# Tidying pass over the fused two-layer kernel: tile-count names, unused helper and semaphore, and the PE's ordering against the fp16 identity cast

A Trainium2 kernel in raw Bass, reviewed for correctness before it was run.

## The reference

~~~python
import numpy as np
import jax
import jax.numpy as jnp
def _softmax(x, axis=-1):
    return jax.nn.softmax(x, axis=axis)
def _gelu(x):
    return jax.nn.gelu(x, approximate=True)
def _silu(x):
    return jax.nn.silu(x)
def _sigmoid(x):
    return jax.nn.sigmoid(x)
def _layernorm(x, axis=-1, eps=1e-05):
    m = jnp.mean(x, axis=axis, keepdims=True)
    v = jnp.var(x, axis=axis, keepdims=True)
    return (x - m) / jnp.sqrt(v + eps)
def _scatter_add(tgt, idx, src, axis=0):
    return tgt.at[idx].add(src)
def _segment_sum(src, seg, n):
    return jax.ops.segment_sum(src, seg, n)
kernel_name = 'mk_adaln_ffn_d2_seqx_r4_058f0b'
def setup_inputs(seed: int=0):
    np.random.seed(seed)
    _w = jnp.asarray
    def _rec_inputs():
        import jax
        import jax.numpy as jnp
        _rk = jax.random.key(seed)
        x = -0.000125 + 0.9999 * jax.random.normal(jax.random.fold_in(_rk, 1), (32, 64, 1024), jnp.float32)
        _lenS = 64 - jax.random.randint(jax.random.fold_in(_rk, 7), (32,), 0, max(1, 64 // 4) + 1, jnp.int32)
        _lenS2 = 64 - jax.random.randint(jax.random.fold_in(_rk, 8), (32,), 0, max(1, 64 // 4) + 1, jnp.int32)
        itok_B_0_7 = jax.random.randint(jax.random.fold_in(_rk, 11), (32,), 0, 8, jnp.int32)
        itok_B_78_3631 = jax.random.randint(jax.random.fold_in(_rk, 12), (32,), 78, 908, jnp.int32)
        return (x, itok_B_0_7, itok_B_78_3631)
    x, itok_B_0_7, itok_B_78_3631 = _rec_inputs()
    def _L0_cond_setup():
        import jax, jax.numpy as jnp
        import numpy as np
        TOP_K = 2
        LANG_BIAS = 5.0
        SCALING = 32.0 / 16.0
        LANGUAGE_PAD_ID = -1
        key = jax.random.key(seed)
        ks = jax.random.split(key, 6)
        B, T, D, O, E, R = (4, 512, 1024, 1024, 8, 16)
        x = jax.random.normal(ks[0], (B, T, D), dtype=jnp.float32)
        language_ids = jax.random.randint(ks[1], (B,), 0, E).astype(jnp.int64)
        W = jax.random.normal(ks[2], (O, D), dtype=jnp.float32) * (1.0 / np.sqrt(D))
        Wr = jax.random.normal(ks[3], (E, D), dtype=jnp.float32) * (1.0 / np.sqrt(D))
        A = jax.random.normal(ks[4], (E, R, D), dtype=jnp.float32) * (1.0 / np.sqrt(D))
        Bm = jax.random.normal(ks[5], (O, R), dtype=jnp.float32) * 0.0
        Bm = jnp.broadcast_to(Bm, (E, O, R)) + jax.random.normal(ks[5], (E, O, R), dtype=jnp.float32) * 0.02
        return {'x': x, 'language_ids': language_ids, 'W': W, 'Wr': Wr, 'A': A, 'B': Bm}
    _L0_cond_all = _L0_cond_setup()
    _L0_cond_in = {k: v for k, v in _L0_cond_all.items() if k in ('W', 'Wr', 'A', 'B')}
    del _L0_cond_all
    def _L0_ffn_setup():
        import jax, jax.numpy as jnp
        import numpy as np
        HID, BOT, RDIM, NSLOT, K, VB = (1024, 64, 48, 256, 8, 64)
        TAU_LOW, TAU_HIGH, EARLY_EXIT = (0.5, 2.0, 0.05)
        def _uncertainty(h, Wu1, bu1, Wu2, bu2):
            var = jnp.var(h, axis=-1)
            log_var = jnp.log1p(var)
            norm_var = log_var / (jnp.mean(log_var) + 1e-06)
            learned = (jax.nn.gelu(h @ Wu1.T + bu1) @ Wu2.T + bu2)[..., 0]
            return jnp.clip(norm_var * 0.5 + jax.nn.sigmoid(learned) * 2.5, 0.0, 5.0)
        key = jax.random.key(seed)
        ks = jax.random.split(key, 12)
        B, S = (2, 512)
        return {'hidden_states': jax.random.normal(ks[0], (B, S, HID), dtype=jnp.float32), 'Wq': jax.random.normal(ks[1], (BOT, HID), dtype=jnp.float32) / np.sqrt(HID), 'Wr': jax.random.normal(ks[2], (RDIM, BOT), dtype=jnp.float32) / np.sqrt(BOT), 'aux_keys': jax.random.normal(ks[3], (NSLOT, BOT), dtype=jnp.float32) * 0.01, 'aux_values': jax.random.normal(ks[4], (NSLOT, HID), dtype=jnp.float32) * 0.02, 'Wvd': jax.random.normal(ks[5], (VB, HID), dtype=jnp.float32) * 0.1 / np.sqrt(HID), 'Wvu': jax.random.normal(ks[6], (HID, VB), dtype=jnp.float32) * 0.1 / np.sqrt(VB), 'Wu1': jax.random.normal(ks[7], (HID // 4, HID), dtype=jnp.float32) / np.sqrt(HID), 'bu1': jnp.zeros((HID // 4,), dtype=jnp.float32), 'Wu2': jax.random.normal(ks[8], (1, HID // 4), dtype=jnp.float32) * 0.01, 'bu2': jnp.zeros((1,), dtype=jnp.float32), 'gate_w1': jnp.float32(0.5), 'gate_bias': jnp.float32(-1.0), 'log_rel': jnp.zeros((NSLOT,), dtype=jnp.float32)}
    _L0_ffn_all = _L0_ffn_setup()
    _L0_ffn_in = {k: v for k, v in _L0_ffn_all.items() if k in ('Wq', 'Wr', 'aux_keys', 'aux_values', 'Wvd', 'Wvu', 'Wu1', 'bu1', 'Wu2', 'bu2', 'gate_w1', 'gate_bias', 'log_rel')}
    del _L0_ffn_all
    def _L1_cond_setup():
        import math
        import jax, jax.numpy as jnp
        import numpy as np
        B, H, N, L = (16, 64, 64, 1024)
        DT_MIN, DT_MAX = (0.001, 0.1)
        def _get_kernel(log_dt, C, log_A_real, A_imag, length):
            dt = jnp.exp(log_dt)
            Cc = C[..., 0] + 1j * C[..., 1]
            A = -jnp.exp(log_A_real) + 1j * A_imag
            dtA = A * dt[:, None]
            Ct = Cc * (jnp.exp(dtA) - 1.0) / A
            P = dtA[:, :, None] * jnp.arange(length, dtype=jnp.float32)
            K = 2.0 * jnp.einsum('hn,hnl->hl', Ct, jnp.exp(P)).real
            return K
        key = jax.random.key(seed)
        ks = jax.random.split(key, 5)
        u = jax.random.normal(ks[0], (B, H, L), dtype=jnp.float32)
        log_dt = jax.random.uniform(ks[1], (H,), dtype=jnp.float32) * (math.log(DT_MAX) - math.log(DT_MIN)) + math.log(DT_MIN)
        C = jax.random.normal(ks[2], (H, N, 2), dtype=jnp.float32)
        log_A_real = jnp.log(0.5 * jnp.ones((H, N), dtype=jnp.float32))
        A_imag = math.pi * jnp.broadcast_to(jnp.arange(N, dtype=jnp.float32), (H, N))
        D = jax.random.normal(ks[3], (H,), dtype=jnp.float32)
        length = jax.random.randint(ks[4], (B,), 1, L + 1, dtype=jnp.int32)
        return {'u': u, 'log_dt': log_dt, 'C': C, 'log_A_real': log_A_real, 'A_imag': A_imag, 'D': D, 'length': length}
    _L1_cond_all = _L1_cond_setup()
    _L1_cond_in = {k: v for k, v in _L1_cond_all.items() if k in ('log_dt', 'C', 'log_A_real', 'A_imag', 'D')}
    del _L1_cond_all
    def _L1_ffn_setup():
        import jax, jax.numpy as jnp
        import numpy as np
        DIM = 1024
        INTER = 3584
        SPARSITY = 64
        RANK = 16
        key = jax.random.key(seed)
        ks = jax.random.split(key, 5)
        B, T = (64, 1)
        x = jax.random.normal(ks[0], (B, T, DIM), dtype=jnp.float32)
        c1_w = jax.random.normal(ks[1], (RANK, DIM), dtype=jnp.float32) * (1.0 / np.sqrt(DIM))
        c2_w = jax.random.normal(ks[2], (INTER, RANK), dtype=jnp.float32) * (1.0 / np.sqrt(RANK))
        w1 = jax.random.normal(ks[3], (INTER, DIM), dtype=jnp.float32) * (1.0 / np.sqrt(DIM))
        w2t = jax.random.normal(ks[4], (INTER, DIM), dtype=jnp.float32) * (1.0 / np.sqrt(INTER))
        return {'x': x, 'c1_w': c1_w, 'c2_w': c2_w, 'w1': w1, 'w2t': w2t}
    _L1_ffn_all = _L1_ffn_setup()
    _L1_ffn_in = {k: v for k, v in _L1_ffn_all.items() if k in ('c1_w', 'c2_w', 'w1', 'w2t')}
    del _L1_ffn_all
    return {'x': x, 'itok_B_0_7': itok_B_0_7, 'itok_B_78_3631': itok_B_78_3631, 'L0_cond_W': _L0_cond_in['W'], 'L0_cond_Wr': _L0_cond_in['Wr'], 'L0_cond_A': _L0_cond_in['A'], 'L0_cond_B': _L0_cond_in['B'], 'L0_ffn_Wq': _L0_ffn_in['Wq'], 'L0_ffn_Wr': _L0_ffn_in['Wr'], 'L0_ffn_aux_keys': _L0_ffn_in['aux_keys'], 'L0_ffn_aux_values': _L0_ffn_in['aux_values'], 'L0_ffn_Wvd': _L0_ffn_in['Wvd'], 'L0_ffn_Wvu': _L0_ffn_in['Wvu'], 'L0_ffn_Wu1': _L0_ffn_in['Wu1'], 'L0_ffn_bu1': _L0_ffn_in['bu1'], 'L0_ffn_Wu2': _L0_ffn_in['Wu2'], 'L0_ffn_bu2': _L0_ffn_in['bu2'], 'L0_ffn_gate_w1': _L0_ffn_in['gate_w1'], 'L0_ffn_gate_bias': _L0_ffn_in['gate_bias'], 'L0_ffn_log_rel': _L0_ffn_in['log_rel'], 'L1_cond_log_dt': _L1_cond_in['log_dt'], 'L1_cond_C': _L1_cond_in['C'], 'L1_cond_log_A_real': _L1_cond_in['log_A_real'], 'L1_cond_A_imag': _L1_cond_in['A_imag'], 'L1_cond_D': _L1_cond_in['D'], 'L1_ffn_c1_w': _L1_ffn_in['c1_w'], 'L1_ffn_c2_w': _L1_ffn_in['c2_w'], 'L1_ffn_w1': _L1_ffn_in['w1'], 'L1_ffn_w2t': _L1_ffn_in['w2t']}
def reference(x, itok_B_0_7, itok_B_78_3631, L0_cond_W, L0_cond_Wr, L0_cond_A, L0_cond_B, L0_ffn_Wq, L0_ffn_Wr, L0_ffn_aux_keys, L0_ffn_aux_values, L0_ffn_Wvd, L0_ffn_Wvu, L0_ffn_Wu1, L0_ffn_bu1, L0_ffn_Wu2, L0_ffn_bu2, L0_ffn_gate_w1, L0_ffn_gate_bias, L0_ffn_log_rel, L1_cond_log_dt, L1_cond_C, L1_cond_log_A_real, L1_cond_A_imag, L1_cond_D, L1_ffn_c1_w, L1_ffn_c2_w, L1_ffn_w1, L1_ffn_w2t):
    import jax
    import jax.numpy as jnp
    def _L0_cond_ref(x, language_ids, W, Wr, A, B):
        import jax, jax.numpy as jnp
        import numpy as np
        TOP_K = 2
        LANG_BIAS = 5.0
        SCALING = 32.0 / 16.0
        LANGUAGE_PAD_ID = -1
        base = jnp.einsum('btd,od->bto', x, W)
        E = Wr.shape[0]
        logits = jnp.einsum('btd,ed->bte', x.astype(jnp.float32), Wr.astype(jnp.float32))
        expert_targets = language_ids
        valid = expert_targets >= 0
        tgt = jnp.where(valid, expert_targets, 0)
        bias = jax.nn.one_hot(tgt, E, dtype=logits.dtype) * LANG_BIAS
        bias = jnp.where(valid[:, None], bias, 0.0)
        logits = logits + bias[:, None, :]
        topw, topi = jax.lax.top_k(logits, TOP_K)
        weights = jax.nn.softmax(topw, axis=-1)
        gates = jnp.sum(jax.nn.one_hot(topi, E, dtype=weights.dtype) * weights[..., None], axis=-2)
        gates = gates.astype(x.dtype)
        h = jnp.einsum('btd,erd->bter', x, A)
        lora_out = jnp.einsum('bter,bte,eor->bto', h, gates, B)
        return base + SCALING * lora_out
    def _L0_ffn_ref(hidden_states, Wq, Wr, aux_keys, aux_values, Wvd, Wvu, Wu1, bu1, Wu2, bu2, gate_w1, gate_bias, log_rel):
        import jax, jax.numpy as jnp
        import numpy as np
        HID, BOT, RDIM, NSLOT, K, VB = (1024, 64, 48, 256, 8, 64)
        TAU_LOW, TAU_HIGH, EARLY_EXIT = (0.5, 2.0, 0.05)
        def _uncertainty(h, Wu1, bu1, Wu2, bu2):
            var = jnp.var(h, axis=-1)
            log_var = jnp.log1p(var)
            norm_var = log_var / (jnp.mean(log_var) + 1e-06)
            learned = (jax.nn.gelu(h @ Wu1.T + bu1) @ Wu2.T + bu2)[..., 0]
            return jnp.clip(norm_var * 0.5 + jax.nn.sigmoid(learned) * 2.5, 0.0, 5.0)
        query = hidden_states @ Wq.T
        rq = query @ Wr.T
        rk = aux_keys @ Wr.T
        router_scores = jnp.einsum('bsr,nr->bsn', rq, rk) / np.sqrt(RDIM) + log_rel
        top_scores, top_idx = jax.lax.top_k(router_scores, K)
        sel_keys = aux_keys[top_idx]
        attn = jnp.einsum('bsd,bskd->bsk', query, sel_keys) / np.sqrt(BOT) + log_rel[top_idx]
        w = jax.nn.softmax(attn, axis=-1)
        sel_vals = aux_values[top_idx]
        aux_out = jnp.einsum('bsk,bskh->bsh', w, sel_vals)
        aux_out = aux_out @ Wvd.T @ Wvu.T
        u = _uncertainty(hidden_states, Wu1, bu1, Wu2, bu2)
        u_norm = jnp.clip((u - TAU_LOW) / (TAU_HIGH - TAU_LOW), 0.0, 1.0)
        gate = jax.nn.sigmoid(gate_w1 * u_norm + gate_bias)
        gate = jnp.where(gate < EARLY_EXIT, 0.0, gate)
        return hidden_states + gate[..., None] * aux_out
    def _L1_cond_ref(u, log_dt, C, log_A_real, A_imag, D, length):
        import math
        import jax, jax.numpy as jnp
        import numpy as np
        B, H, N, L = (16, 64, 64, 1024)
        DT_MIN, DT_MAX = (0.001, 0.1)
        def _get_kernel(log_dt, C, log_A_real, A_imag, length):
            dt = jnp.exp(log_dt)
            Cc = C[..., 0] + 1j * C[..., 1]
            A = -jnp.exp(log_A_real) + 1j * A_imag
            dtA = A * dt[:, None]
            Ct = Cc * (jnp.exp(dtA) - 1.0) / A
            P = dtA[:, :, None] * jnp.arange(length, dtype=jnp.float32)
            K = 2.0 * jnp.einsum('hn,hnl->hl', Ct, jnp.exp(P)).real
            return K
        Bq, Hq, Lq = u.shape
        K = _get_kernel(log_dt, C, log_A_real, A_imag, Lq)
        n = 2 * Lq
        kf = jnp.fft.rfft(K, n=n)
        uf = jnp.fft.rfft(u, n=n)
        y = jnp.fft.irfft(uf * kf[None], n=n)[..., :Lq]
        y = y + u * D[:, None]
        mask = (jnp.arange(Lq)[None, :] < length[:, None]).astype(u.dtype)
        return y * mask[:, None, :]
    def _L1_ffn_ref(x, c1_w, c2_w, w1, w2t):
        import jax, jax.numpy as jnp
        import numpy as np
        DIM = 1024
        INTER = 3584
        SPARSITY = 64
        RANK = 16
        B, T, M = x.shape
        xf = x.reshape(B * T, M)
        inter = xf @ c1_w.T @ c2_w.T
        n_blocks = INTER // SPARSITY
        blk = inter.reshape(B * T, n_blocks, SPARSITY)
        idx = jnp.argmax(blk, axis=-1) + jnp.arange(0, INTER, SPARSITY)
        w1_g = w1[idx]
        w2_g = w2t[idx]
        h = jax.nn.relu(jnp.einsum('bkm,bm->bk', w1_g, xf))
        out = jnp.einsum('bk,bkm->bm', h, w2_g)
        return out.reshape(B, T, M)
    x = x + _L0_ffn_ref(_L0_cond_ref(x, itok_B_0_7, L0_cond_W, L0_cond_Wr, L0_cond_A, L0_cond_B), L0_ffn_Wq, L0_ffn_Wr, L0_ffn_aux_keys, L0_ffn_aux_values, L0_ffn_Wvd, L0_ffn_Wvu, L0_ffn_Wu1, L0_ffn_bu1, L0_ffn_Wu2, L0_ffn_bu2, L0_ffn_gate_w1, L0_ffn_gate_bias, L0_ffn_log_rel)
    x = x + _L1_ffn_ref(_L1_cond_ref(x, L1_cond_log_dt, L1_cond_C, L1_cond_log_A_real, L1_cond_A_imag, L1_cond_D, itok_B_78_3631), L1_ffn_c1_w, L1_ffn_c2_w, L1_ffn_w1, L1_ffn_w2t)
    return x
_drawn_inputs = setup_inputs
def setup_inputs(seed=0):
    import zlib
    import numpy as np
    out = dict(_drawn_inputs(seed))
    spreads = {'L0_ffn_bu1': (0.0, 2.0),
     'L0_ffn_log_rel': (0.0, 2.0),
     'L1_cond_log_A_real': (-0.6931471824645996, 0.2)}
    factors = {'L0_cond_Wr': 3.689,
     'L0_ffn_Wq': 25.155,
     'L0_ffn_Wr': 27.846,
     'L0_ffn_aux_keys': 25.744,
     'L0_ffn_aux_values': 24.628,
     'L0_ffn_Wvd': 24.662,
     'L0_ffn_Wvu': 25.156,
     'L0_ffn_Wu1': 64.0,
     'L0_ffn_Wu2': 64.0}
    for name, (base, spread) in spreads.items():
        noise = np.random.default_rng([zlib.crc32(name.encode()), seed]).standard_normal(out[name].shape)
        drawn = base * np.exp(spread * noise) if base else spread * noise
        out[name] = jnp.asarray(drawn.astype(out[name].dtype))
    for name, factor in factors.items():
        out[name] = (out[name] * factor).astype(out[name].dtype)
    return out
~~~

## The kernel before

This version passed the check below.

Parts that the change does not touch are left out, as marked.

~~~python
from contextlib import ExitStack
import numpy as np
import concourse.bass as bass
from concourse import mybir
F32 = mybir.dt.float32
F16 = mybir.dt.float16
I32 = mybir.dt.int32
ALU = mybir.AluOpType
ACT = mybir.ActivationFunctionType
AX_X = mybir.AxisListType.X
P = 128
B, H, L = 32, 64, 1024
TOK = B * H
KT = L // P
GT = 512
NG = TOK // GT
TPG = GT // P
BPT = P // H
BPG = GT // H
HPG = H // NG
NE, RK = 8, 16
BOT, RD, NS = 64, 48, 256
UH = 256
SN = 64
TA, TB = 32, 32
RANK, INTER, BLK = 16, 3584, 64
IT = INTER // P
CI = 4
NC = IT // CI
RING = 6
BODY = 3
PAIR = 2 * P
STEP = 2
NT = TOK // P
SPC = NT // STEP
ST = STEP * P
OP = KT // 2
KROWS = L + P
RB = 32
C1R = 80
S_W = 64.0
S_R = 16.0
TWO_PI = 6.283185
LN2_HI, LN2_LO = 0.693359375, -2.12194440e-4
MAGIC = 12582912.0
BIG = 1.0e30
C_TB, C_TA, C_POS, C_EXP, C_PHA, C_PHB, C_SGN, C_ONE, C_E64, C_ID = 0, 32, 64, 72, 80, 81, 82, 83, 84, 85
C_N = C_ID + P
K_REL = C_N
K_SCAL = K_REL + NS
K_BU1, K_WU2 = K_SCAL + 3, K_SCAL + 5
K_MODE = K_WU2 + 2
K_N = K_MODE + 5 * H
def shape_constants():
# ... lines 55 to 57 left out
    c[:, C_POS:C_POS + KT] = np.arange(KT)[None] * P + np.arange(P)[::-1, None]
    c[:, C_EXP:C_EXP + NE] = np.arange(NE)
    c[:SN, C_PHA] = 0.25
    c[SN:, C_PHB] = 0.25
# ... lines 62 to 85 left out
def build(nc, xB, WT, WrT, AT, BT, WqT, Wr, Wr2T, keysT, valuesT, WvdT, WvuT, Wu1T, packed, Dh, c1P, c2T, w1L, w2, ids,
          lens, out):
    with ExitStack() as ctx:
        def sem(name):
            return ctx.enter_context(nc.semaphore(name))
        OUT = ctx.enter_context(nc.sbuf_tensor("OUT", [P, B, KT, H], F32))
        OUTF = OUT[:, :, :, :].rearrange("p b k h -> p (b k h)")
        OUTV = OUT[:, :, :, :].rearrange("p b k h -> p k b h")
        XF = ctx.enter_context(nc.sbuf_tensor("XF", [P, KT * TOK], F32))
        WORDS = 20440
        AR = ctx.enter_context(nc.sbuf_tensor("AR", [P, WORDS], F32))
        PS = ctx.enter_context(nc.psum_tensor("PS", [P, 8, 512], F32))
        PSH = PS[:, :, :].bitcast(F16)
        kp = nc.dram_tensor("taps", (2, H, KROWS), F16).ap()
        xr = Arena(XF, KT * TOK)
        Wsp = [xr.take([KT, L], F16) for _ in range(2)]
        xsp = [xr.take([KT, GT], F16) for _ in range(2)]
        hsp = [xr.take([KT, GT], F16) for _ in range(2)]
        assert xr.at == KT * TOK
        xr = Arena(XF, KT * TOK)
        fsp = [xr.take([KT, TOK], F16) for _ in range(2)]
        perm_i = AR[:, WORDS - B:WORDS].bitcast(I32)
        len_s = AR[:, WORDS - 2 * B:WORDS - B]
        a = Arena(AR, WORDS - 2 * B)
        cst = a.take([K_N])
        lrel = cst[:, K_REL:K_REL + NS]
        scal, bu1s, wu2s = cst[:, K_SCAL:K_SCAL + 3], cst[:, K_BU1:K_BU1 + 2], cst[:, K_WU2:K_WU2 + 2]
        stage = [a.take([L]) for _ in range(4)]
        e_g = stage[0].rearrange("p (t n) -> p t n", t=TPG)
        eT = stage[1].rearrange("p (n t) -> p n t", n=2)
        z_at = a.at - 2 * L
        z_all = AR[:, z_at:z_at + TOK]
        zsp = stage[0].bitcast(F16).rearrange("p (g t) -> p g t", g=NG)
        u1_at = a.at
        U1 = [a.take([KT, UH], F16) for _ in range(2)]
        Asp = [a.take([KT, P], F16) for _ in range(2)]
        Bsp = [a.take([L], F16) for _ in range(2)]
        Qsp = [a.take([KT, BOT + 1], F16) for _ in range(2)]
        Rsp = [a.take([KT, NE], F16) for _ in range(2)]
        h32 = a.take([2, GT])
        sq = a.take([GT])
        acc = a.take([GT])
        ones = sq[:, 0:P]
        gl = a.take([2, GT])
        Gx, gTs = gl[:, 0, :], gl[:, 1, :]
        hg32 = a.take([GT])
        kf = hg32[0:TA, :].rearrange("p (h b) -> p h b", h=HPG)
        hgsp = [a.take([GT], F16) for _ in range(2)]
        ksp = [a.take([HPG, TB], F16, TA) for _ in range(2)]
        qT = a.take([GT])
        MK = a.take([2 * NS])
        AV = a.take([2, 2 * BOT])
        SA = a.take([2 * NS])
        tm = a.take([NS])
        ph = [a.take([HPG, TB]) for _ in range(3)]
        mg = [a.take([HPG, TB]) for _ in range(2)]
        small = a.take([15, H])
        gts = a.take([7, TPG * NE])
        gs = a.take([6, TPG])
        st = a.take([3, TOK // P])
        seall = a.take([TOK // P])
        nm = a.take([2])
        v8 = a.take([8])
        gate = a.take([12, NT])
        b5 = gate[:, 0:NE, :].rearrange("p a b -> p (a b)").rearrange("p (t e) -> p t e", t=NT)
        zpad = gate[:, NE:12, :].rearrange("p a b -> p (a b)").bitcast(F16)
        ids_f = tm[:, NT:2 * NT]
        nkf = tm[:, 6 * NT:8 * NT].rearrange("p (a t) -> p a t", a=2)
        nk_i = tm[:, 8 * NT:9 * NT].bitcast(I32)
        row_i = tm[0:B, 160:160 + B + 2].bitcast(I32)
        row_f = sq[0:B, 0:B + 2]
        row_key, own_key = sq[0:B, 40:40 + B], sq[0:B, 72:73]
        longer, at_place = sq[0:B, 80:80 + B], sq[0:B, 112:112 + B]
        rank = sq[0:B, 73:74]
        spread = acc[0:B, 0:3 * P].rearrange("p (a c) -> p a c", a=3)
        Dall = a.take([H], F32, TA)
        c = Arena(AR, WORDS)
        c.at = u1_at
        wvu32 = c.take([L])
        wvu = [c.take([L], F16) for _ in range(2)]
        ident = cst[:, C_ID:C_ID + P]
        diag = [x.rearrange("p (t c) -> p t c", t=TPG) for x in (gl[:, 0, :], gl[:, 1, :], MK, SA)]
        modes = cst[:, K_MODE:K_N].rearrange("p (a h) -> p a h", a=5)
        logs, exps = modes[:, 0:2, :], small[:, 0:2, :]
        dt_s, are_s = exps[:, 0, :], exps[:, 1, :]
        aim_s, cr_s, ci_s = (modes[:, i, :] for i in range(2, 5))
        R_s, th_s, s1_s, s2_s = (small[:, i, :] for i in range(2, 6))
        t_ = [small[:, 6 + i, :] for i in range(9)]
# ... lines 174 to 178 left out
        msp = [f.take([2, CI, ST], F16) for _ in range(2)]
        a1s = f.take([TOK], F16, C1R)
        c2s = f.take([INTER], F16, C1R)
        mk_at = f.at
# ... lines 183 to 231 left out
        s_qT = sem("query_in_sbuf")
        s_u = sem("uncertainty_hidden_ready")
        s_gl = sem("gelu_done")
        s_sc = sem("scores_ready")
        s_scr = sem("scores_read")
        s_t = sem("attention_masked")
        s_e = sem("attention_exp_done")
        s_st = sem("token_sums_ready")
        s_str = sem("token_sums_read")
        s_rexp = sem("state_exp_small")
        s_dsm = sem("state_reciprocal")
        s_ph = sem("state_phases_ready")
        s_phd = sem("state_waves_done")
        s_L = sem("state_factors_ready")
        s_k = sem("taps_ready")
        s_kc = sem("taps_split")
        s_kst = sem("taps_stored")
        s_pz = sem("tap_zeros_made")
        s_dve = sem("vector_step")
        s_pool = sem("pool_step")
        s_one = sem("query_ones_set")
        s_wvu = sem("Wvu_loaded")
        s_var = sem("variance_ready")
        s_lv = sem("log_variance_ready")
        s_lvs = sem("log_variance_sums_ready")
        s_un = sem("uncertainty_ready")
        s_sg = sem("gate_sigmoid_ready")
        s_gate = sem("gate_ready")
        s_ulp = sem("x1_lo_made_by_gpsimd")
        s_idf = sem("identity_cast")
        s_bm = sem("block_max_ready")
        s_out = sem("out_stored")
        s_gsum = sem("log_var_summed")
        s_eT = sem("attention_turned")
        s_eTs = sem("attention_turned_in_sbuf")
        s_dg = sem("gates_on_diagonal")
        s_gb = sem("gates_spread_over_partitions")
        s_zg = sem("memory_gated")
        s_zh = sem("memory_hi_made")
        s_zl = sem("memory_lo_made")
        s_wh = sem("Wvu_hi_made")
        s_wl = sem("Wvu_lo_made")
        s_z = sem("memory_read")
        s_zc = sem("memory_reading_copied")
        s_aux = sem("memory_out_ready")
        s_x1 = sem("x1_ready")
        s_uh = sem("x1_hi_made")
        s_ul = sem("x1_lo_made")
        s_lenl = sem("lengths_loaded")
        s_ym = sem("length_mask_made")
        s_tp = [sem(f"toeplitz{i}_loaded") for i in range(4)]
        s_cv = sem("head_convolved")
        s_y = sem("y_masked")
        s_yh = sem("y_hi_made")
        s_yl = sem("y_lo_made")
# ... lines 287 to 303 left out
        START = 4
        from_start = [s_str, s_scr, s_hev, s_kc, s_gl, s_oadd, s_sq, s_x1, s_y, s_yh, s_yl, s_a1l, s_oa, s_o, s_e]
        pieces = [
            (Rsp[0], Rsp[1], WrT.rearrange("(k p) e -> p k e", p=P), [KT, NE], S_R),
            (Asp[0], Asp[1], AT.rearrange("(k p) e -> p k e", p=P), [KT, P], S_W),
        ]
# ... lines 310 to 318 left out
        NPC = len(pieces)
        N_A = 2
        X_AT = N_A + 4
        XP = KT // 2
        BANK0 = [2, 3, 5, 6, 7, 2, 3, 2]
        WIDE = 5
        X1_BANK = [4, 6, 7]
        DVE_LO = (2, 5)
# ... lines 327 to 329 left out
        RINGED = [n for n in range(NPC) if not N_A <= n < N_A + KT]
        STAGES = 4
# ... lines 332 to 334 left out
            if N_A <= n < N_A + KT:
                return OUTF[:, KT * GT + (n - N_A) * L:KT * GT + (n - N_A + 1) * L]
            s = stage[stage_of(n)][:, 0:int(np.prod(shape))]
            return s.rearrange("p (a b) -> p a b", a=shape[0]) if len(shape) == 2 else s
        def arrived(eng, n):
            if N_A <= n < N_A + KT:
                eng.wait_ge(s_wt[n - N_A], 16)
            else:
                eng.wait_ge(s_stage[stage_of(n)], 16 * (RINGED.index(n) // STAGES + 1))
        def head_of(x, h, n):
            v = x.rearrange("p k (b h) -> p k h b", h=H)
            return v[:, :, bass.ds(h, n), :] if n > 1 else v[:, :, bass.ds(h, 1), :].rearrange("p k c b -> p k (c b)")
        def batches(g):
            return bass.ds(g * BPG, BPG)
        def by_batch(x):
            return x.rearrange("p (b h) -> p b h", h=H) if len(x.shape) == 2 else x.rearrange("p k (b h) -> p k b h", h=H)
        def tok(g):
            return bass.ds(g * GT, GT)
        small_loads = [(cst, packed), (Dall[TA - 1:TA, :], Dh)]
        small_loads += [(row_i[:, 0:B], lens.partition_broadcast(B)), (row_i[:, B:B + 1], lens.unsqueeze(1)),
                        (row_i[:, B + 1:B + 2], ids.unsqueeze(1))]
        vT, spare = [OUTF[:, (NG - 1) * KT * GT + i * KT * NS:(NG - 1) * KT * GT + (i + 1) * KT * NS]
                     .rearrange("p (k n) -> p k n", k=KT) for i in range(2)]
        fold_keys, fold_rk = spare[0:BOT, 0, :], spare[0:RD, 1, :]
        fold_wr, fold_wr2 = spare[0:RD, 2, 0:BOT], spare[0:BOT, 3, 0:RD]
        vdT = [spare[:, 4 + k // 4, BOT * (k % 4):BOT * (k % 4) + BOT] for k in range(KT)]
        NSM = len(small_loads)
        small_loads += [(fold_wr, Wr), (fold_wr2, Wr2T), (fold_keys, keysT), (vT, valuesT.rearrange("(k p) n -> p k n", p=P))]
        small_loads += [(spare[:, 4 + i, :].rearrange("p (k e) -> p k e", k=4),
                         WvdT.rearrange("(k p) e -> p k e", p=P)[:, 4 * i:4 * i + 4, :]) for i in range(2)]
        NSF = len(small_loads)
        w1v = w1L.rearrange("t p c -> (t p) c")
        def w1_source(pair, q):
            return w1v[bass.ds(pair * P, P), q * 512:q * 512 + 512]
        def w2_source(it, half):
            return w2[bass.ds(it * P, P), half * 512:half * 512 + 512]
        def as4(x):
            return x.rearrange("p (k i) -> p k i", k=4)
        N_C1, N_W1, N_C2, N_W2 = 2, 2 + 2 * CI, 2 + 2 * CI + 8, 2 + 2 * CI + 8 + 6
        CPC = INTER // 8
        W1_SLOTS = [(0, 1), (0, 2), (1, 2)]
        W1_EARLY = [1, 0, 0]
        def chunk_pieces(s, phase, last=False):
            def w1_pair(which):
                slot = W1_SLOTS[(phase + 1) % BODY][which]
                return [(1, w1_source((s + 1) * (CI // 2) + which, q), slot * KT * PAIR + q * 512) for q in range(4)]
            def w2_half(c, tile, half):
                slot = (CI * (phase + c) + tile) % RING
                return (2, w2_source((s + c) * CI + tile, half), slot * L + half * 512)
            own = [w2_half(0, 2, 1), w2_half(0, 3, 1)]
            if last:
                return own
            early = W1_EARLY[phase]
            return (own + w1_pair(early)
                    + [w2_half(1, t, h) for t in range(2) for h in range(2)]
                    + w1_pair(1 - early) + [w2_half(1, 2, 0), w2_half(1, 3, 0)])
        def first(n):
            return isinstance(n, int) and n == 0
        w2_first = [(0, 0), (0, 1), (1, 0), (1, 1), (2, 0), (3, 0)]
        PPC = 16
        AT_STEP = [((0, 1), (), (), ()), ((), (), (2,), (3,)), ((), (), (4,), (5,)), ((), (), (6,), (7,)),
                   ((), (), (8,), (9,)), ((), (), (), ()), ((), (10,), (11,), (12, 13)), ((), (), (), (14, 15))]
        def w1_flat(part):
            return w1r[part].rearrange("p a b c -> p (a b c)")
        def ring_slot(part, ring, at):
            flat = w1_flat(part) if ring == 1 else w2r[part].rearrange("p a b -> p (a b)")
            return flat[:, at:at + 512]
        POOL_DEN, POOL_HALF = 31, 34
        PREV = 5
        KST_FIRST, KST_GROUP = 32, 32 * HPG
# ... lines 405 to 409 left out
        def _(sp):
# ... lines 411 to 416 left out
            for n, (hi, lo, src, shape, _) in enumerate(pieces):
                if n == X_AT:
# ... lines 419 to 421 left out
                    most_tiles = nc.values_load_multi_w_load_instructions(
                        nk_i[0:1, NT - 1:NT], engines=(mybir.EngineType.SP,), min_val=2, max_val=KT)[1][0]
                if n in RINGED and RINGED.index(n) >= STAGES:
                    before = RINGED[RINGED.index(n) - STAGES]
# ... lines 426 to 428 left out
                if n == N_A - 1:
                    for dst, fold_src in small_loads[NSM:]:
                        sp.dma_start(dst, fold_src, allow_slow_non_contiguous=True).then_inc(s_fold, 16)
            sp.wait_ge(s_pz, 2)
# ... lines 433 to 519 left out
        def _(pe):
# ... lines 521 to 530 left out
            def fold():
                pe.wait_ge(s_fold, 16 * (NSF - NSM))
                pe.matmul(PS[0:RD, 4, 0:NS], fold_wr2, fold_keys, start=True, stop=True).then_inc(s_pre, 1)
                for n in range(2):
                    for k in range(KT):
                        mm = pe.matmul(PS[:, 4, NS + BOT * n:NS + BOT * n + BOT], vT[:, k, n * P:n * P + P], vdT[k],
                                       start=(k == 0), stop=(k == KT - 1))
                mm.then_inc(s_pre, 1)
                pe.wait_ge(s_prev, 4)
                pe.matmul(PS[0:BOT, 4, 0:NS], fold_wr, fold_rk, start=True, stop=True).then_inc(s_pre, 1)
            def read_memory(g, part):
                if part < 2:
# ... lines 543 to 555 left out
            def group(g, is_first=False):
# ... lines 557 to 570 left out
                def logits():
                    for t in range(TPG):
                        for k in range(KT):
                            mm = mm3(PS[:, 0, NE * t:NE * t + NE], [x[:, k, t * P:t * P + P] for x in xsp],
                                     [w[:, k, :] for w in Rsp], k, KT)
                    mm.then_inc(s_lg, 1)
# ... lines 577 to 665 left out
                for t in range(TPG):
                    c = slice(t * P, t * P + P)
                    pe.matmul(PS[:, 6, t:t + 1], qT[0:BOT + 1, c], cst[0:BOT + 1, C_E64:C_E64 + 1], start=True, stop=True)
                    pe.matmul(PS[:, 6, 4 + t:5 + t], acc[:, c], cst[:, C_ONE:C_ONE + 1], start=True, stop=True)
                    pe.matmul(PS[:, 6, 8 + t:9 + t], gl[:, 0, c], wu2s[:, 0:1], start=True, stop=False)
                    mm = pe.matmul(PS[:, 6, 8 + t:9 + t], gl[:, 1, c], wu2s[:, 1:2], start=False, stop=True)
# ... lines 672 to 698 left out
            def convolve(q, blocks):
                for i in range(8):
# ... lines 701 to 712 left out
                    mm.then_inc(s_cv, 1)
            with pe.If(tiles[NT - 1] < KT):
                with pe.Fori(0, H // 8) as q:
                    convolve(q, KT - 1)
# ... lines 717 to 730 left out
            def inter(n, s, j, t):
                if not first(n):
                    pe.wait_ge(s_mk, STEP * n + t - 1)
                T = STEP * j + t
# ... lines 735 to 739 left out
                T, (a_, b_) = STEP * j + t, W1_SLOTS[phase]
                dst = PS[:, 2 + t, :]
                def operands(k):
                    if isinstance(k, int):
                        y = [x[:, k, T * P:T * P + P] for x in fsp]
                        return y, [w[:, a_:b_ + 1:b_ - a_, k, :] for w in w1r]
                    y = [x[:, bass.ds(k, 1), T * P:T * P + P].rearrange("p a b -> p (a b)") for x in fsp]
                    return y, [w[:, a_:b_ + 1:b_ - a_, bass.ds(k, 1), :].rearrange("p s a b -> p s (a b)") for w in w1r]
                (yh, yl), (wh, wl) = operands(0)
                pe.matmul(dst, yh, wh, start=True, stop=False)
                pe.matmul(dst, yh, wl, start=False, stop=False)
                with pe.Fori(1, tiles[T]) as k:
                    (kh, kl), (vh, vl) = operands(k)
                    pe.matmul(dst, kh, vh, start=False, stop=False)
                    pe.matmul(dst, kh, vl, start=False, stop=False)
                    pe.matmul(dst, kl, vh, start=False, stop=False)
                pe.matmul(dst, yl, wh, start=False, stop=True).then_inc(s_g1, 1)
            def turn(n, t):
                pe.wait_ge(s_mh, STEP * n + t + 1)
                pe.wait_ge(s_ml, STEP * n + t + 1)
                if not first(n):
                    pe.wait_ge(s_mTs, STEP * n + t - 1)
                for part in range(2):
                    for i in range(CI):
                        at = (part * CI + i) * P
                        mm = pe.transpose(PSH[:, 4 + t, at:at + P], mtok[t][:, part, i * P:i * P + P], idF)
                mm.then_inc(s_mT, 1)
            pe.wait_ge(s_fhi, N_W1)
            pe.wait_ge(s_flo, N_W1)
            for t in range(STEP):
                hidden(0, 0, 0, t)
            pe.wait_ge(s_fhi, N_C2)
            pe.wait_ge(s_flo, N_C2)
            pe.wait_ge(s_a1h, 1)
            pe.wait_ge(s_a1l, START + 1)
            for t in range(STEP):
                inter(0, 0, 0, t)
            for t in range(STEP):
                rank_product(2 + t)
                turn(0, t)
            pe.wait_ge(s_a1h, NG)
            pe.wait_ge(s_a1l, START + NG)
            def chunk(s, phase, last=False):
                for j in range(SPC):
                    n = SPC * s + j
                    wrap = (j + 1) // SPC
                    nj, nphase = (j + 1) % SPC, (phase + wrap) % BODY
                    more = not (last and wrap)
                    if more:
                        for t in range(STEP):
                            inter(n + 1, s + wrap, nj, t)
                    pe.wait_ge(s_mTs, STEP * n + STEP)
                    for o in range(KT):
                        if j == 0 and o in (0, KT // 2):
                            pe.wait_ge(s_fhi, N_W2 + PPC * s + (2 if o else 0))
# ... lines 795 to 816 left out
        def _(act):
            act.wait_ge(s_pz, 2)
            for dst, src in small_loads[:NSM]:
                act.dma_start(dst, src, allow_slow_non_contiguous=True).then_inc(s_small, 16)
            def hi_piece(n):
# ... lines 822 to 824 left out
            def folded():
                act.wait_ge(s_pre, 2)
                act.activation(fold_rk, PS[0:RD, 4, 0:NS], ACT.Copy).then_inc(s_prev, 1)
                act.activation(MK[0:BOT, NS:2 * NS], fold_keys, ACT.Copy, scale=BOT ** -0.5).then_inc(s_prev, 1)
                for i in range(2):
                    act.activation(AV[:, :, BOT * i:BOT * i + BOT], PS[:, 4, NS:NS + 2 * BOT].rearrange("p (n c) -> p n c", n=2),
# ... lines 831 to 853 left out
            def group(g, is_first=False, last=False):
# ... lines 855 to 882 left out
                for t in range(TPG):
# ... lines 884 to 888 left out
                    at = bass.ds(TPG * g + t, 1)
                    act.activation(e_g[:, t, :], tm, ACT.Exp, bias=nm[:, t % 2:t % 2 + 1], accum_out=seall[:, at]).then_inc(s_e, 1)
            group(0, is_first=True)
            with act.Fori(1, NG - 1) as g:
# ... lines 893 to 897 left out
            turned_memory(NG - 1, 1)
            act.activation(gate[:, 4, :], st[:, 2, :], ACT.Sigmoid, bias=scal[:, 0:1]).then_inc(s_lv, 1)
            act.wait_ge(s_un, 1)
            act.activation(gate[:, 7, :], gate[:, 6, :], ACT.Sigmoid, bias=scal[:, 2:3], scale=scal[:, 1:2]).then_inc(s_sg, 1)
# ... lines 902 to 915 left out
            act.wait_ge(s_lenl, 32)
            act.activation(idF, id32, ACT.Copy).then_inc(s_idf, 1)
            def piece(n, par, dst, src, scale):
                act.wait_ge(s_fst[par], 8 * (n - par) + 16)
# ... lines 920 to 970 left out
            def chunk(s, phase, last=False):
                what = chunk_pieces(s, phase, last)
                def pieces_of(js):
                    for j in js:
# ... lines 975 to 978 left out
                        elif j == 2:
                            act.wait_ge(s_g1, NT * s + 1)
                        elif j == 10:
                            act.wait_ge(s_g1, NT * s + NT)
                        elif j == 14:
                            act.wait_ge(s_o, START + OP * (SPC * s + SPC - 1) + OP // 2)
# ... lines 985 to 1004 left out
        def _(dve):
# ... lines 1006 to 1022 left out
            dve.wait_ge(s_small, 16 * NSM)
            digit, own = cst[0:B, C_TB:C_TB + B], cst[0:B, C_POS:C_POS + 1]
            step(dve.tensor_copy(row_f, row_i))
            step(dve.tensor_scalar(row_f[:, 0:B + 1], row_f[:, 0:B + 1], 0.0, float(L), ALU.max, ALU.min))
            step(dve.scalar_tensor_tensor(out=row_key, in0=row_f[:, 0:B], scalar=float(B), in1=digit, op0=ALU.mult, op1=ALU.add))
            step(dve.scalar_tensor_tensor(out=own_key, in0=row_f[:, B:B + 1], scalar=float(B), in1=own, op0=ALU.mult, op1=ALU.add))
            step(dve.tensor_scalar(longer, row_key, float(P - B), own_key, ALU.add, ALU.is_gt))
            step(dve.tensor_reduce(rank, longer, AX_X, ALU.add))
            step(dve.tensor_scalar(at_place, digit, rank, None, ALU.is_equal))
            step(dve.tensor_scalar(spread[:, 0, :], own.broadcast_to([B, P]), -1.0, P - 1.0, ALU.mult, ALU.add))
            step(dve.tensor_copy(spread[:, 1, :], row_f[:, B:B + 1].broadcast_to([B, P])))
            dve.tensor_copy(spread[:, 2, :], row_f[:, B + 1:B + 2].broadcast_to([B, P])).then_inc(s_key, 1)
            dve.wait_ge(s_sort, 1)
            dve.tensor_copy(perm_i, PS[:, 7, 0:B]).then_inc(s_perm, 1)
            step(dve.tensor_copy(len_s, PS[:, 7, B:2 * B]))
            for i in range(BPT):
                step(dve.tensor_copy(ids_f[H * i:H * i + H, :],
                                     PS[H * i:H * i + H, 7, 2 * B:3 * B].rearrange("p (t c) -> p c t", c=BPT)[:, i, :]))
            step(dve.tensor_reduce(nkf[:, 0, :], len_s.rearrange("p (t c) -> p t c", c=BPT), AX_X, ALU.max))
            step(dve.tensor_scalar(nkf[:, 1, :], nkf[:, 0, :], 1.0 / P, (P - 1.0) / P - 0.5 + 0.5 / P, ALU.mult, ALU.add))
            step(dve.tensor_scalar(nkf[:, 1, :], nkf[:, 1, :], 2.0, float(KT), ALU.max, ALU.min))
            step(dve.tensor_scalar(nkf[:, 0, :], nkf[:, 1, :], MAGIC, -MAGIC, ALU.add, ALU.add))
            dve.tensor_copy(nk_i, nkf[:, 0, :]).then_inc(s_nk, 1)
            for n in range(N_A, X_AT):
                lo_piece(n)
            for k in range(0, KT, 2):
                dve.wait_ge(s_xh, k // 2 + 1)
                dve.tensor_tensor(by_batch(xsp[1][:, k:k + 2, :]), OUTV[:, k:k + 2, batches(0), :], by_batch(xsp[0][:, k:k + 2, :]),
                                  ALU.subtract)\
                   .then_inc(s_xl, 1)
            step(dve.tensor_tensor(b5, cst[:, C_EXP:C_EXP + NE].unsqueeze(1).broadcast_to([P, TOK // P, NE]),
                                   ids_f.unsqueeze(2).broadcast_to([P, TOK // P, NE]), ALU.is_equal))
            step(dve.tensor_scalar(b5, b5, 5.0, None, ALU.mult))
            for n in range(X_AT, N_A + KT):
                lo_piece(n)
            dve.wait_ge(s_pool, POOL_DEN)
            dve.reciprocal(t_[0], t_[0]).then_inc(s_dsm, 1)
            for n in range(N_A + KT, NPC):
                lo_piece(n)
            def t8(i):
                return gts[:, i, :].rearrange("p (t e) -> p t e", t=TPG)
            def wide(ap, n):
                return ap.unsqueeze(2).broadcast_to([P, TPG, n])
            def row(ap):
                return ap.unsqueeze(1).broadcast_to([P, TPG, NE])
            iota = cst[:, C_EXP:C_EXP + NE]
            def split_taps(g):
                dve.wait_ge(s_k, g + 1)
                dve.wait_ge(s_kst, KST_FIRST + g * KST_GROUP)
                step(dve.tensor_scalar(kf, PS[0:TA, 5, :].rearrange("p (h b) -> p h b", h=HPG), 2.0 * S_W, None, ALU.mult))
                step(dve.scalar_tensor_tensor(out=kf[:, :, TB - 1], in0=Dall[:, bass.ds(g * HPG, HPG)], scalar=S_W,
                                              in1=kf[:, :, TB - 1], op0=ALU.mult, op1=ALU.add))
                dve.tensor_copy(ksp[0], kf).then_inc(s_kc, 1)
                dve.wait_ge(s_kc, START + 2 * g + 1)
                dve.tensor_tensor(ksp[1], kf, ksp[0], ALU.subtract).then_inc(s_kc, 1)
            def token_sums(g):
                dve.wait_ge(s_st, g + 1)
                dve.tensor_copy(st[:, :, bass.ds(TPG * g, TPG)], PS[:, 6, 0:3 * TPG].rearrange("p (a t) -> p a t", a=3))\
                   .then_inc(s_str, 1)
            def variances():
# ... lines 1083 to 1085 left out
                step(dve.memset(ones, 1.0))
                step(dve.tensor_scalar(gate[:, 0, :], st[:, 0, :], 1.0 / L, None, ALU.mult))
                step(dve.tensor_tensor(gate[:, 1, :], gate[:, 0, :], gate[:, 0, :], ALU.mult))
                dve.scalar_tensor_tensor(out=gate[:, 1, :], in0=st[:, 1, :], scalar=1.0 / L, in1=gate[:, 1, :], op0=ALU.mult,
                                         op1=ALU.subtract).then_inc(s_var, 1)
            def group(g, last=False):
                dve.wait_ge(s_lg, g + 1)
                Lg = t8(0)
                step(dve.scalar_tensor_tensor(out=Lg, in0=PS[:, 0, 0:TPG * NE].rearrange("p (t e) -> p t e", t=TPG),
                                              scalar=1.0 / S_R, in1=b5[:, TPG * g:TPG * g + TPG, :], op0=ALU.mult, op1=ALU.add))
                for i in range(2):
                    eq, cand, one = t8(1), t8(2), t8(3 + i)
                    top, first = gs[:, i, :], gs[:, 5, :]
                    step(dve.tensor_reduce(top, Lg, AX_X, ALU.max))
                    step(dve.tensor_tensor(eq, Lg, wide(top, NE), ALU.is_equal))
                    step(dve.scalar_tensor_tensor(out=cand, in0=eq, scalar=-100.0, in1=row(iota), op0=ALU.mult, op1=ALU.add))
                    step(dve.tensor_reduce(first, cand, AX_X, ALU.min))
                    step(dve.tensor_tensor(one, cand, wide(first, NE), ALU.is_equal))
                    if i == 0:
                        step(dve.scalar_tensor_tensor(out=t8(5), in0=one, scalar=-BIG, in1=Lg, op0=ALU.mult, op1=ALU.add))
# ... lines 1106 to 1110 left out
                step(dve.tensor_tensor(gs[:, 1, :], gs[:, 0, :], gs[:, 3, :], ALU.mult))
                step(dve.tensor_tensor(t8(1), t8(3), wide(gs[:, 0, :], NE), ALU.mult))
                step(dve.tensor_tensor(t8(2), t8(4), wide(gs[:, 1, :], NE), ALU.mult))
                step(dve.tensor_tensor(gts[:, 6, :], gts[:, 1, :], gts[:, 2, :], ALU.add))
                dve.tensor_copy(Gx.rearrange("p (e r) -> p e r", r=RK),
                                gts[:, 6, :].unsqueeze(2).broadcast_to([P, TPG * NE, RK])).then_inc(s_gx, 1)
                dve.wait_ge(s_gTs, g + 1)
                dve.wait_ge(s_ha, g + 1)
# ... lines 1119 to 1131 left out
                for t in range(TPG):
                    dve.wait_ge(s_sc, TPG * g + t + 1)
                    dve.tensor_tensor(SA.rearrange("p (a n) -> p a n", a=2), PS[:, 1 + 3 * (t % 2), :].rearrange("p (a n) -> p a n", a=2),
                                      lrel.unsqueeze(1).broadcast_to([P, 2, NS]), ALU.add).then_inc(s_scr, 1)
                    dve.wait_ge(s_scr, START + TPG * g + t + 1)
                    step(dve.max(v8, SA[:, 0:NS]))
                    dve.wait_ge(s_e, START + TPG * g + t)
                    step(dve.match_replace(tm, v8, SA[:, 0:NS], -3.0e38))
                    step(dve.tensor_tensor(tm, tm, SA[:, 0:NS], ALU.is_equal))
                    step(dve.scalar_tensor_tensor(out=tm, in0=tm, scalar=-BIG, in1=SA[:, NS:2 * NS], op0=ALU.mult, op1=ALU.add))
                    dve.tensor_reduce(nm[:, t % 2:t % 2 + 1], tm, AX_X, ALU.max, negate=True).then_inc(s_t, 1)
# ... lines 1143 to 1152 left out
            dve.wait_ge(s_lv, 2)
            step(dve.tensor_scalar(gate[:, 3, 1:2], PS[:, 3, 0:1], 1.0 / TOK, 1e-6, ALU.mult, ALU.add))
            step(dve.reciprocal(gate[:, 3, 2:3], gate[:, 3, 1:2]))
            step(dve.tensor_scalar(gate[:, 5, :], gate[:, 2, :], gate[:, 3, 2:3], 0.5, ALU.mult, ALU.mult))
# ... lines 1157 to 1163 left out
            dve.wait_ge(s_e, START + NG * TPG)
            step(dve.reciprocal(gate[:, 9, :], seall))
            step(dve.tensor_tensor(gate[:, 10, :], gate[:, 8, :], gate[:, 9, :], ALU.mult))
            for g in range(NG):
                dve.tensor_tensor(diag[g], ident.unsqueeze(1).broadcast_to([P, TPG, P]),
                                  gate[:, 10, TPG * g:TPG * g + TPG].unsqueeze(2).broadcast_to([P, TPG, P]), ALU.mult)\
                   .then_inc(s_dg, 1)
            dve.wait_ge(s_wh, 1)
# ... lines 1172 to 1259 left out
            def mask(n, t):
# ... lines 1261 to 1268 left out
                dve.tensor_tensor(mk[:, t, :].rearrange("p (k i) -> p k i", i=BLK), sc,
                                  bm.unsqueeze(2).broadcast_to([P, CI * P // BLK, BLK]), ALU.is_equal).then_inc(s_mk, 1)
            def masked(n, t):
                dve.wait_ge(s_mk, STEP * n + t + 1)
# ... lines 1273 to 1336 left out
        def _(pool):
# ... lines 1338 to 1406 left out
            tt(s2_s, s2_s, den, ALU.mult)
            ts(s1_s, s1_s, cst[:, C_SGN:C_SGN + 1], 0.0, ALU.mult, ALU.add)
            def group(g):
                hs = bass.ds(g * HPG, HPG)
                def head(x):
                    return x[:, hs].unsqueeze(2).broadcast_to([P, HPG, TB])
                def ramp(at):
                    return cst[:, at:at + TB].unsqueeze(1).broadcast_to([P, HPG, TB])
                E2, EA, EB = ph
                tt(E2, head(th_s), ramp(C_TB), ALU.mult)
                ts(E2, E2, cst[:, C_PHA:C_PHA + 1], 0.0, ALU.add, ALU.add)
                fraction(E2, E2, mg[0])
                tt(EA, head(th_s), ramp(C_TA), ALU.mult)
                ts(EB, EA, cst[:, C_PHB:C_PHB + 1], 0.0, ALU.add, ALU.add)
                ts(EA, EA, cst[:, C_PHA:C_PHA + 1], 0.0, ALU.add, ALU.add)
                fraction(EB, EB, mg[0])
                fraction(EA, EA, mg[0])
# ... lines 1424 to 1451 left out
def kernel(**inputs):
# ... lines 1453 to 1463 left out
    def rows(x):
        return np.broadcast_to(np.asarray(x).reshape(1, -1), (P, np.asarray(x).size))
    modes = [v["L1_cond_log_A_real"].T, v["L1_cond_A_imag"].T, Cm[:, :, 0].T, Cm[:, :, 1].T]
    packed = np.concatenate(
# ... lines 1468 to 1471 left out
    arrays = {
        "xB": v["x"].transpose(0, 2, 1).reshape(B, KT, P, H).transpose(0, 2, 1, 3).reshape(B * P, KT * H),
        "WT": v["L0_cond_W"].T,
        "WrT": v["L0_cond_Wr"].T,
        "AT": v["L0_cond_A"].reshape(NE * RK, L).T,
        "BT": v["L0_cond_B"].transpose(0, 2, 1).reshape(NE * RK, L),
        "WqT": v["L0_ffn_Wq"].T,
        "Wr": v["L0_ffn_Wr"],
        "Wr2T": v["L0_ffn_Wr"].T,
        "keysT": v["L0_ffn_aux_keys"].T,
        "valuesT": v["L0_ffn_aux_values"].T,
        "WvdT": v["L0_ffn_Wvd"].T,
# ... lines 1484 to 1496 left out
    for name, a in arrays.items():
        a = np.ascontiguousarray(a)
        given[f"in_{name}"] = a
        args.append(nc.dram_tensor(f"in_{name}", a.shape, mybir.dt.from_np(a.dtype), kind="ExternalInput").ap())
    args.append(nc.dram_tensor("out_0", (B * P, KT * H), F32, kind="ExternalOutput").ap())
# ... lines 1502 to 1505 left out
~~~

## The change

The change cleans up the kernel without altering its arithmetic. It writes the token-tile count as `NT` in place of `TOK // P`, drops the `s_gate` semaphore and the `as4` helper, and wraps one long line. It also makes the tensor engine wait explicitly on `s_idf` before the second feed-forward phase, so that the fp16 identity `idF` used by the transposes in `turn` is ordered by its own semaphore.

~~~diff
--- before.py
+++ after.py
@@ -141,10 +141,10 @@
         mg = [a.take([HPG, TB]) for _ in range(2)]
         small = a.take([15, H])
         gts = a.take([7, TPG * NE])
         gs = a.take([6, TPG])
-        st = a.take([3, TOK // P])
-        seall = a.take([TOK // P])
+        st = a.take([3, NT])
+        seall = a.take([NT])
         nm = a.take([2])
         v8 = a.take([8])
         gate = a.take([12, NT])
         b5 = gate[:, 0:NE, :].rearrange("p a b -> p (a b)").rearrange("p (t e) -> p t e", t=NT)
@@ -255,9 +255,8 @@
         s_lv = sem("log_variance_ready")
         s_lvs = sem("log_variance_sums_ready")
         s_un = sem("uncertainty_ready")
         s_sg = sem("gate_sigmoid_ready")
-        s_gate = sem("gate_ready")
         s_ulp = sem("x1_lo_made_by_gpsimd")
         s_idf = sem("identity_cast")
         s_bm = sem("block_max_ready")
         s_out = sem("out_stored")
@@ -358,19 +357,18 @@
         fold_keys, fold_rk = spare[0:BOT, 0, :], spare[0:RD, 1, :]
         fold_wr, fold_wr2 = spare[0:RD, 2, 0:BOT], spare[0:BOT, 3, 0:RD]
         vdT = [spare[:, 4 + k // 4, BOT * (k % 4):BOT * (k % 4) + BOT] for k in range(KT)]
         NSM = len(small_loads)
-        small_loads += [(fold_wr, Wr), (fold_wr2, Wr2T), (fold_keys, keysT), (vT, valuesT.rearrange("(k p) n -> p k n", p=P))]
+        small_loads += [(fold_wr, Wr), (fold_wr2, Wr2T), (fold_keys, keysT),
+                        (vT, valuesT.rearrange("(k p) n -> p k n", p=P))]
         small_loads += [(spare[:, 4 + i, :].rearrange("p (k e) -> p k e", k=4),
                          WvdT.rearrange("(k p) e -> p k e", p=P)[:, 4 * i:4 * i + 4, :]) for i in range(2)]
         NSF = len(small_loads)
         w1v = w1L.rearrange("t p c -> (t p) c")
         def w1_source(pair, q):
             return w1v[bass.ds(pair * P, P), q * 512:q * 512 + 512]
         def w2_source(it, half):
             return w2[bass.ds(it * P, P), half * 512:half * 512 + 512]
-        def as4(x):
-            return x.rearrange("p (k i) -> p k i", k=4)
         N_C1, N_W1, N_C2, N_W2 = 2, 2 + 2 * CI, 2 + 2 * CI + 8, 2 + 2 * CI + 8 + 6
         CPC = INTER // 8
         W1_SLOTS = [(0, 1), (0, 2), (1, 2)]
         W1_EARLY = [1, 0, 0]
@@ -763,8 +761,9 @@
                     for i in range(CI):
                         at = (part * CI + i) * P
                         mm = pe.transpose(PSH[:, 4 + t, at:at + P], mtok[t][:, part, i * P:i * P + P], idF)
                 mm.then_inc(s_mT, 1)
+            pe.wait_ge(s_idf, 1)
             pe.wait_ge(s_fhi, N_W1)
             pe.wait_ge(s_flo, N_W1)
             for t in range(STEP):
                 hidden(0, 0, 0, t)
@@ -1049,10 +1048,10 @@
                 dve.wait_ge(s_xh, k // 2 + 1)
                 dve.tensor_tensor(by_batch(xsp[1][:, k:k + 2, :]), OUTV[:, k:k + 2, batches(0), :], by_batch(xsp[0][:, k:k + 2, :]),
                                   ALU.subtract)\
                    .then_inc(s_xl, 1)
-            step(dve.tensor_tensor(b5, cst[:, C_EXP:C_EXP + NE].unsqueeze(1).broadcast_to([P, TOK // P, NE]),
-                                   ids_f.unsqueeze(2).broadcast_to([P, TOK // P, NE]), ALU.is_equal))
+            step(dve.tensor_tensor(b5, cst[:, C_EXP:C_EXP + NE].unsqueeze(1).broadcast_to([P, NT, NE]),
+                                   ids_f.unsqueeze(2).broadcast_to([P, NT, NE]), ALU.is_equal))
             step(dve.tensor_scalar(b5, b5, 5.0, None, ALU.mult))
             for n in range(X_AT, N_A + KT):
                 lo_piece(n)
             dve.wait_ge(s_pool, POOL_DEN)
~~~

## The check

The check is the build for the chip, then a run in the instruction-level simulator with its race detector on. The run must end, and the outputs must be finite and agree with the reference within bounds. The ways it can end:

A. it passes
B. a data race: two accesses to the same memory (SBUF, PSUM or DRAM) that nothing orders, a PSUM bank conflict among them
C. a semaphore race: a wait that different increments can meet, or an increment or clear that is not ordered with a wait and can change what the wait sees
D. deadlock or hang: instructions wait on each other for ever, whether the build finds the cycle, the simulator stops, or the run times out
E. NaN or inf turns up in an output or on the way
F. wrong values: finite, but they differ from the reference by more than the check allows
G. a read of memory that was never written or still holds another tile's data, or an access out of bounds
H. the build refuses the kernel: no space, an operand or instruction that the hardware rules do not allow, or a check of the builder such as low-precision accumulation
I. the chip stops the program with an error

## The review, before the run

**The new wait, `pe.wait_ge(s_idf, 1)`.** This is the only change that affects execution.
- The increment is `act.activation(idF, id32, ACT.Copy).then_inc(s_idf, 1)`. It sits in straight-line ScalarE code, so it runs once, and a threshold of 1 is exact.
- `s_idf` is not in the visible `from_start` list, so it should start at 0 and no pre-charge can satisfy the wait early. No other increment or clear of it is visible.
- The wait is at the top level of the PE program, after the definition of `turn` and before the first `hidden(0, 0, 0, t)`. It runs once, outside `pe.If` and `pe.Fori`.

**Deadlock.** A cycle would need ScalarE's cast to depend on PE work that comes after the new wait.
- Just before the cast ScalarE has `act.wait_ge(s_lenl, 32)`, a DMA count of two transfers at 16 each.
- The cast precedes `def piece(n, par, dst, src, scale)`, whose body begins `act.wait_ge(s_fst[par], ...)`. ScalarE makes the first high halves of the feed-forward weights there.
- The next PE line was already `pe.wait_ge(s_fhi, N_W1)`, with N_W1 = 2 + 2·4 = 10. Those increments should come from the pieces that follow the cast in ScalarE's in-order stream.
- PE therefore already waited for ScalarE to pass the cast, and the new wait adds no new dependency edge.

**Race on `idF`.** Its writer is that one activation. Its visible reader is `pe.transpose(PSH[:, 4 + t, at:at + P], mtok[t][:, part, i * P:i * P + P], idF)`. The reader was already ordered through later ScalarE work, and now has a direct semaphore attached to the writing instruction. Ordering only gets stronger. The PSUM banks and the order of PE's accesses to them do not change.

**Removal of `s_gate`.** A remaining use would be a NameError at build. The gate chain shown uses `s_lv`, `s_un`, `s_sg` and `s_dg`, and the diagonals are released by `.then_inc(s_dg, 1)`. No visible line waits on or increments `s_gate`. The unprinted DVE lines between the `gate[:, 5, :]` computation and `dve.wait_ge(s_e, START + NG * TPG)` are where a use could sit. This is the least trusted place, together with `as4`.

**Removal of `as4`.** No visible call remains. The weight sources `w1_source` and `w2_source` and the slot helpers slice directly. The four-way rearrange of `spare` for the WvdT load is written inline.

**`TOK // P` to `NT`.**
- TOK = 32·64 = 2048 and P = 128, so both are 16. `NT = TOK // P` is defined at module level and `gate = a.take([12, NT])` already used it in the same function, so it is not a scope hazard.
- `st` stays [3, 16] and `seall` stays [16]. All later arena offsets are unchanged, including `gate`, `b5`, `zpad` and the overlays at `u1_at`.
- The `b5` broadcasts remain [128, 16, 8], which matches `b5` split with `t=NT`. `ids_f = tm[:, NT:2 * NT]` has 16 columns, as the compare needs.

**`small_loads`.** Only the line break moved. The order is the same four entries followed by the two WvdT entries, so NSM = 5, NSF = 11, and `pe.wait_ge(s_fold, 16 * (NSF - NSM))` still equals 96 for six DMAs.

**Semaphore budget.** One fewer is allocated, so there is no new pressure on the semaphores.

**Numerics, uninitialised reads, operand rules.** No compute instruction, dtype, scale or access pattern differs from the version that passed. NaN, wrong values, unwritten reads and hardware refusals have no new source.

The remaining risk is a stale reference in unprinted code, or a ScalarE dependency there that would make the wait circular. The visible order argues against the second.

Chances: A 96%, B 0.5%, C 0.5%, D 1%, E 0.2%, F 0.4%, G 0.2%, H 1%, I 0.2%.

Forecast: A

## The result

The version passed the check.

## Which parts matter

Each of these was run through the same check:

- the change without its part at lines 145 to 146 (from `st = a.take([3, TOK // P])`) of the kernel before: passed the check
- the change without its part at lines 259 to 259 (from `s_gate = sem("gate_ready")`) of the kernel before: passed the check
- the change without its part at lines 767 to 767 (from `pe.wait_ge(s_fhi, N_W1)`) of the kernel before: passed the check

## Why

**The added wait.** `pe.wait_ge(s_idf, 1)` is the only edit that puts a new instruction in any engine's program.
- Its increment is on the cast itself: `act.activation(idF, id32, ACT.Copy).then_inc(s_idf, 1)`. That line is outside every loop and runs once. `s_idf` is not in `from_start`, so one increment meets a threshold of 1.
- The wait is at the top level of the PE program, after the definition of `turn` and before the first `hidden`. PE meets it once.

**No deadlock.** In code order, ScalarE passes its groups, `act.wait_ge(s_un, 1)` and `act.wait_ge(s_lenl, 32)`, and then reaches the cast. PE reaches the wait after its memory phase and the `convolve` loops. The full version ended its run, so nothing ScalarE needs before the cast comes from PE work after the wait.

**The wait is not needed to pass.** The change without it also passed, with the race detector on. The read of `idF` in `pe.transpose(PSH[:, 4 + t, at:at + P], ...)` was therefore already ordered after the cast.
- Likely paths are `pe.wait_ge(s_fhi, N_W1)`, if those increments follow the cast on ScalarE, and the waits in `turn` on `s_mh` and `s_ml`.
- The lines that increment these semaphores are not printed, so the run shows that an ordering exists but does not name the edge.

**Slips that would break it (not run).**
- A threshold of 2 would hang PE, since only one increment of `s_idf` is visible.
- Placing the wait before PE's first group should also hang. PE would stop at the wait, which then precedes `mm.then_inc(s_lg, 1)` in `logits`. DVE would stop at `dve.wait_ge(s_lg, g + 1)` at the latest and never reach the later gate chain. ScalarE would stop at `act.wait_ge(s_un, 1)` at the latest, which precedes the cast. The line that increments `s_un` is not printed; this takes it to be in the DVE gate code.

**`NT` for `TOK // P`.** Both are 2048 / 128 = 16, so `st`, `seall` and every arena offset after them stay the same. The change without the `st` and `seall` part passed, so the two spellings are interchangeable there.
- A neighbouring name would not be. With `NG` = 4, `st` would have 4 columns, while `token_sums` writes `bass.ds(TPG * g, TPG)`, which reaches column 15 at g = 3. Later tiles would also move down (not run).
- The `b5` broadcasts stay [128, 16, 8], matching the split of `b5` with `t=NT`.

**Removed names.** A use of `s_gate` or `as4` in code that the build executes would raise a name error. The full version built, so no executed line uses either. The version that keeps `s_gate` also passed, so the extra allocation did no harm.

**`small_loads`.** The order and the counts are unchanged: NSM = 5 and NSF = 11. The fold wait is for 16 · 6 = 96, matching six DMAs.

**What the evidence leaves open.** The removal of `as4`, the rewrapped line and the `b5` rename were not left out one at a time; they were in every version run here after the change, so no run isolates them. No run shows which edge orders `idF` when the wait is absent.

## On a chip

The Trainium skill's PSUM page says that an increment attached to the producing engine instruction fires on its completion, and the increment on the cast is attached that way, so the new wait should order PE after the cast on a chip too. Nothing shown includes a run on a chip, and the arithmetic is the same as in the version before, so what stays open is what was open for that version.

## The review in hindsight

The forecast was right. The deciding step was to compare the position of the cast in ScalarE's stream with the position of the new wait in PE's: "PE therefore already waited for ScalarE to pass the cast, and the new wait adds no new dependency edge." The run without the wait agrees with the first half, since it passed with the race detector on.

The sentence is firmer than its ground. One bullet earlier the review says only that the `s_fhi` increments "should come from the pieces that follow the cast", and the lines that make them are not printed. The run shows that some path orders the cast before the transposes, but not that the path goes through `s_fhi`.

The arithmetic on `NT`, the fold count of 96 and the once-only count on `s_idf` were all worked with numbers and hold. Naming leftover uses of `s_gate` and `as4` as the least trusted place was reasonable. The build closed that doubt.

## What to carry to other kernels

When a wait is added in a tidying change, count the increments that can meet it, then check that nothing the incrementing engine needs before that increment depends, directly or through another engine, on the waiting engine's work after the wait. The Trainium skill's page "Trainium Architecture — The Big Picture" says that engines run in parallel and synchronise only through semaphores, so both the order and the danger of a cycle must be read from waits and increments. A wait can make an order explicit that other semaphores already imply: here the version without it passed too. For renamed sizes, put numbers in on both sides, and check that the arena offsets after them stay put.
